# A change to a kernel

A Trainium2 kernel in raw Bass. Each change is traced through the code before it is run; then its result is given, and at the end why.

## The inputs

From the reference program:

~~~python
kernel_name = 'mk_adaln_d1_jaxref_r4_0a29e5'
_drawn_inputs = setup_inputs
def setup_inputs(seed: int=0):
    np.random.seed(seed)
    _w = jnp.asarray
    def _L0_attn_setup():
        import jax, jax.numpy as jnp
        import numpy as np
        B, C, L = (64, 128, 1024)
        key = jax.random.key(seed)
        x = jax.random.normal(key, (B, C, L), dtype=jnp.float32)
        return {'x': x}
    _L0_attn_in = _L0_attn_setup()
    def _L0_ffn_setup():
        import jax, jax.numpy as jnp
        import numpy as np
        D_MODEL = 1024
        D_FF = 2752
        key = jax.random.key(seed)
        k1, k2, k3, k4 = jax.random.split(key, 4)
        x = jax.random.normal(k1, (2, 512, D_MODEL), dtype=jnp.float32)
        W_gate = jax.random.normal(k2, (D_FF, D_MODEL), dtype=jnp.float32) * D_MODEL ** (-0.5)
        W_up = jax.random.normal(k3, (D_FF, D_MODEL), dtype=jnp.float32) * D_MODEL ** (-0.5)
        W_down = jax.random.normal(k4, (D_MODEL, D_FF), dtype=jnp.float32) * D_FF ** (-0.5)
        return {'x': x, 'W_gate': W_gate, 'W_up': W_up, 'W_down': W_down}
    _L0_ffn_in = _L0_ffn_setup()
    _L0_c = _w((lambda *s: np.random.randn(*s).astype(np.float32) * 0.05)(2, 1024))
    _L0_wmod = _w((lambda *s: np.random.randn(*s).astype(np.float32) * 0.05)(1024, 6 * 1024) * 1024 ** (-0.5))
    _d = {'L0_attn_x': _L0_attn_in['x'], 'L0_ffn_W_gate': _L0_ffn_in['W_gate'], 'L0_ffn_W_up': _L0_ffn_in['W_up'], 'L0_ffn_W_down': _L0_ffn_in['W_down'], 'L0_c': _L0_c, 'L0_wmod': _L0_wmod}
    _x0 = _d['L0_attn_x']
    _d['L0_attn_x'] = jax.random.normal(jax.random.fold_in(jax.random.key(seed), 1), (2, 2048, 1024), dtype=_x0.dtype)
    del _x0
    return _d
def setup_inputs(seed=0):
    import zlib
    import numpy as np
    out = dict(_drawn_inputs(seed))
    spreads = {}
    factors = {}
    for name, (base, spread) in spreads.items():
        noise = np.random.default_rng([zlib.crc32(name.encode()), seed]).standard_normal(out[name].shape)
        drawn = base * np.exp(spread * noise) if base else spread * noise
        out[name] = jnp.asarray(drawn.astype(out[name].dtype))
    for name, factor in factors.items():
        out[name] = (out[name] * factor).astype(out[name].dtype)
    return out
~~~

## The kernel

This version passes the check below. Parts that the changes do not touch are left out, as marked.

~~~python
import numpy as np
import concourse.bass as bass
from concourse import mybir
from concourse.alu_op_type import AluOpType as ALU
F32 = mybir.dt.float32
F32R = mybir.dt.float32r
ACT = mybir.ActivationFunctionType
P = 128
NB = 2
D = 1024
C = 2048
F = 2752
KD = D // P
CC = 256
T = NB * CC
NCH = C // CC
NPAIR = NCH // 2
NMOD = 6
FT = F // P
TAIL = F - FT * P
# ... lines 21 to 25 left out
GU = 2 * KD * P
GUT = KD * P
DN = HT * P
NGU = FT + 1
NDN = 2 * KD
NSLOT = NGU + NDN
P_DN0 = HALF0
P_GU1 = P_DN0 + KD
P_TAIL = P_GU1 + HALF1
P_DN1 = P_TAIL + 1
# ... lines 36 to 49 stand in the diff
def build(nc, x, wgu, wgut, wdn, cT, eye, wmod, out):
    base = (nc.sbuf_base + 63) // 64 * 64
    K = 1024
    def sb(name, shape, dt, at):
        return nc.alloc_sbuf_tensor_at(name, [P] + shape, dt, offset=base + at)
    xbuf = [sb("xbuf0", [2, KD, NB, CC], F32, 32 * K), sb("xbuf1", [2, KD, NB, CC], F32, 64 * K)]
    dbuf = [sb("dbuf0", [2, KD, NB, CC], F32, 96 * K), sb("dbuf1", [2, KD, NB, CC], F32, 0)]
    x2_next = sb("x2_next", [KD, NB, CC], F32, 0)
    h_next = sb("h_next", [KD, NB, CC], F32, 16 * K)
    h_hi = sb("h_hi", [HT, T], F32R, 32 * K)
    h_lo = sb("h_lo", [HT, T], F32R, 54 * K)
# ... lines 61 to 71 stand in the diff
    at = [180 * K]
    def small(name, shape, dt=F32):
        size = int(np.prod(shape)) * 4
        t = sb(name, shape, dt, at[0])
        at[0] += (size + 31) // 32 * 32
# ... lines 77 to 93 stand in the diff
    xs = small("xs", [5, KD])
    mod = small("mod", [NMOD, NB, KD])
    ca1 = small("ca1", [NB, KD])
    cb1 = small("cb1", [NB, KD])
    gate_a = small("gate_a", [2, NB, KD])
    gate_t = small("gate_t", [2, NB, KD])
    score = small("score", [NB, NB, KD])
    prob = small("prob", [NB, NB, KD])
# ... lines 102 to 116 stand in the diff
    sem = nc.alloc_semaphore
# ... lines 118 to 133 stand in the diff
    silu_done, h_hi_done, h_ready = sem("silu_done"), sem("h_hi_done"), sem("h_ready")
    xn_hi_ready, xn_ready = sem("xn_hi_ready"), sem("xn_ready")
# ... lines 136 to 143 stand in the diff
        return ap[:, None, :].broadcast_to([P, n, T])
    def tok(ap):
        return ap.rearrange("p k b c -> p k (b c)")
    def kind_of(p):
        if p < P_DN0:
            return "gu", p, GU
        if p < P_GU1:
            return "dn", p - P_DN0, DN
        if p < P_TAIL:
            return "gu", p - KD, GU
        if p == P_TAIL:
            return "tail", FT, GUT
        return "dn", p - P_DN1 + KD, DN
    STEPS = []
    for first, end in ((0, 2), (2, P_DN0), (P_DN0, P_GU1), (P_GU1, P_TAIL), (P_TAIL, P_DN1), (P_DN1, P_DN1 + 1), (P_DN1 + 1, NSLOT)):
# ... lines 159 to 163 left out
        for first, n, per in STEPS:
# ... lines 165 to 170 left out
    block = nc.Block()
    with block as block:
        @block.sync
        def _(sp):
            def load_part(w):
                if w >= WM_RING:
                    sp.wait_ge(mod_done, w - WM_RING + 1)
                sp.dma_start(wm[w % WM_RING][:], wmod[w]).then_inc(wm_loaded[w % WM_RING], 16)
            def load_pair(a):
                if a >= 2:
                    sp.wait_ge(centred, 4 * (a - 1))
                chunk = 2 * ((a + 1) % NPAIR)
                for h in range(2):
                    sp.dma_start(tok(xbuf[a % 2][:, h]), x[chunk + h].rearrange("p (k t) -> p k t", k=KD)).then_inc(
# ... lines 185 to 197 stand in the diff
                if not (isinstance(e, int) and e == 0 and isinstance(ahead, int) and p < 2):
                    sp.wait_ge(lo_ready, e * NSLOT + ahead + (p - 1))
                if kind == "gu":
                    src = wgu[bass.ds(ahead + n, 1), :, :]
                elif kind == "tail":
                    src = wgut[0:1, :, :]
# ... lines 204 to 214 stand in the diff
                sp.dma_start(out[bass.ds(e, 1), :, bass.ds((ahead + m) * T, T)].rearrange("o p t -> (o p) t"),
                             acc[:, bass.ds(ahead + m, 1), :, :].rearrange("p o b c -> p (o b c)")).then_inc(out_stored, 16)
            def chunk(e, last):
                def one(p, ahead):
# ... lines 219 to 222 left out
                    if p == 1 and not last:
                        sp.wait_ge(next_free, e + 1)
                        sp.dma_start(x2_next[:].rearrange("p k b c -> p (k b c)"),
                                     x[bass.ds(e + 1, 1), :, :].rearrange("o p w -> (o p) w")).then_inc(next_x, 16)
                        sp.dma_start(stat1.rearrange("p s t -> p (s t)"),
                                     stats_dram[bass.ds(e + 1, 1), :, :].rearrange("o s t -> o (s t)").broadcast_to(
                                         [P, 2 * T])).then_inc(next_stat, 16)
# ... lines 230 to 232 left out
                chunk(e, False)
            chunk(NCH - 1, True)
            sp.wait_ge(out_stored, 16 * KD * NCH)
        @block.gpsimd
# ... lines 237 to 259 stand in the diff
                def pause(sem_, value):
                    pool.wait_ge(sem_, value)
                    pool.sem_inc(pool_passed, 1)
                def link(ins):
                    ins.then_inc(pool_chain, 1)
                    count[0] += 1
                    pause(pool_chain, e * total + (chain0 + count[0]))
# ... lines 267 to 278 left out
                hk, xk = tok(h_next), tok(x2_next)
                for k in range(KD):
                    link(g.tensor_tensor(hk[:, k, :], xk[:, k, :], stat1[:, 0, :], ALU.subtract))
                    link(g.tensor_tensor(hk[:, k, :], hk[:, k, :], stat1[:, 1, :], ALU.mult))
                    for n in range(NB):
                        cols = slice(n * CC, (n + 1) * CC)
# ... lines 285 to 300 left out
                for k in range(KD):
# ... lines 302 to 304 left out
                    else:
                        link(g.tensor_tensor(pool_sq, hk[:, k, :], hk[:, k, :], ALU.mult))
                        ins = g.tensor_tensor(pool_acc, pool_acc, pool_sq, ALU.add)
# ... lines 308 to 321 left out
            pool.wait_ge(coef_ready, 1)
# ... lines 323 to 327 left out
            pool.wait_ge(out_stored, (NCH - 1) * 16 * KD)
            for k in range(KD):
                g.tensor_copy(tok(acc)[:, k, :], tok(x2_next)[:, k, :]).then_inc(acc_ready, 1)
        @block.scalar
# ... lines 332 to 345 stand in the diff
                    act.wait_ge(mean_mm, t * 4 + (2 * u + h + 3))
                    act.wait_ge(mean_saved[u], t * 16 + 16)
                    s.mul(mean[:, u, h, :], ps_mean[h], 1.0 / D).then_inc(mean_ready, 1)
                def save(u, which, rows, ready, saved):
                    act.wait_ge(ready, t * 4 + (2 * u + 4))
                    chunk = t * 4 + 2 if u == 0 else t * -4 + 4
                    s.dma_start(stats_dram[bass.ds(chunk, 2), which, :].rearrange("(o h) t -> o h t", o=1),
                                rows[0:1, u]).then_inc(saved[u], 16)
                def square(u, h, js):
# ... lines 355 to 371 stand in the diff
                            n = 2 * u * KD + NB * k + b
                            act.wait_ge(xhat_ready, t * (4 * KD) + (n + 1))
                            act.wait_ge(sqsum_done, t * (4 * KD) + (4 * KD + n - 1))
                            s.activation(junk_a[:, b], dbuf[u][:, :, k, b, :], ACT.Square,
# ... lines 376 to 421 stand in the diff
                act.wait_ge(raw_loaded[r], e * (8 * NSLOT) + 8 * ahead + (16 * (p // 2) + 16))
# ... lines 423 to 430 stand in the diff
                    kind, n, _ = kind_of(p)
                    if kind != "dn":
                        rows = P if kind == "gu" else TAIL
                        act.wait_ge(slot_done, e * NSLOT + ahead + (p + 1))
                        act.wait_ge(gu_bank_free, e * NGU + ahead + (n + 1))
                        s.activation(sg[n % 2][0:rows, :], ps_gate[n % 2][0:rows, :], ACT.Silu).then_inc(silu_done, 1)
                    if not (last and p + 2 >= NSLOT):
                        split_hi(p + 2, ahead, e)
                    if p == P_GU1 - 1 and not last:
                        act.wait_ge(stat2_mm, e * 2 + 1)
                        s.mul(mean2, ps_mean2, 1.0 / D).then_inc(mean2_ready, 1)
                    if p == P_TAIL - 2 and not last:
                        act.wait_ge(stat2_mm, e * 2 + 2)
                        s.activation(std2, ps_var2, ACT.Sqrt, bias=eps_t[:, 0:1], scale=1.0 / D).then_inc(std2_ready, 1)
                    if p == P_DN1 and not last:
                        act.wait_ge(h_next_ready, e + 1)
                        for k in range(KD):
                            s.copy(xn_hi[:, k, :], tok(h_next)[:, k, :]).then_inc(xn_hi_ready, 1)
# ... lines 449 to 451 left out
            chunk(NCH - 1, True)
        @block.vector
        def _(dve):
            v = nc.vector
# ... lines 456 to 476 stand in the diff
                                               rstd[:, u, :, b * CC:(b + 1) * CC], ALU.mult, ALU.mult,
                                               accum_out=part[:, u, b, k:k + 1]).then_inc(xhat_ready, 1)
                def cross(u, k):
                    n = KD * u + k
                    dve.wait_ge(xhat_ready, t * (4 * KD) + NB * (n + 1))
                    dve.wait_ge(cross_done, t * (2 * KD) + (2 * KD + n - 1))
                    v.tensor_tensor_reduce(junk_v[:, k % 2], dbuf[u][:, :, k, 0, :], dbuf[u][:, :, k, 1, :], 1.0, 0.0, ALU.mult,
                                           ALU.add, accum_out=part[:, u, 4, k:k + 1]).then_inc(cross_done, 1)
                centre(0, 0)
# ... lines 486 to 494 stand in the diff
                for u in range(2):
                    dve.wait_ge(rstd_ready, t * 4 + (2 * u + 4))
                    for k in range(KD):
# ... lines 498 to 505 stand in the diff
                ins.then_inc(dve_chain, 1)
# ... lines 507 to 523 stand in the diff
            link(v.tensor_tensor(xs[:], sums[:, 0], sums[:, 1], ALU.add))
            sa = mod[:, 0]
            w0, w1, w2, w3, w4 = (t_[:] for t_ in tmp)
# ... lines 527 to 543 left out
            for m in range(NB):
                ins = v.tensor_tensor(score[:, :, m], score[:, :, m], w0, ALU.subtract)
# ... lines 546 to 550 left out
            for m in range(NB):
                ins = v.tensor_tensor(prob[:, :, m], prob[:, :, m], w1, ALU.mult)
            link(ins)
            ga = gate_a[:, 0]
            for n in range(NB):
                v.scalar_tensor_tensor(att[:, n, n], prob[:, n, n], 1.0, ga[:, n], ALU.add, ALU.mult)
                ins = v.tensor_tensor(att[:, n, 1 - n], prob[:, n, 1 - n], ga[:, n], ALU.mult)
            link(ins)
            for n in range(NB):
                v.tensor_tensor(coef[:, 0, n], att[:, n, n], ca1[:, n], ALU.mult)
                v.tensor_tensor(coef[:, 1, n], att[:, n, 1 - n], ca1[:, 1 - n], ALU.mult)
                v.tensor_tensor(w2[:, n], att[:, n, n], sa[:, n], ALU.mult)
                ins = v.tensor_tensor(w3[:, n], att[:, n, 1 - n], sa[:, 1 - n], ALU.mult)
# ... lines 564 to 569 stand in the diff
                    ins = v.scalar_tensor_tensor(u_0[:, k, n, :], xhat_0[:, k, 1 - n, :], coef[:, 1, n, k:k + 1],
                                                 u_0[:, k, n, :], ALU.mult, ALU.add)
                link(ins)
# ... lines 573 to 587 stand in the diff
                    cols = slice(n * CC, (n + 1) * CC)
                    ins = v.scalar_tensor_tensor(xn_lo[:, k, cols], d_0[:, k, n, :], mod[:, 3, n, k:k + 1],
                                                 xn_hi[:, k, cols].bitcast(F32), ALU.add, ALU.subtract)
                ins.then_inc(xn_ready, 1)
# ... lines 592 to 613 stand in the diff
                    kind, n, _ = kind_of(p)
                    if kind == "gu":
                        i = n if n < HALF0 else n - HALF0
                        tile = bass.ds(ahead + i, 1)
                        dve.wait_ge(silu_done, e * NGU + ahead + (n + 1))
                        dve.wait_ge(h_ready, e * NGU + ahead + (n + 1))
                        v.tensor_tensor(prod[:], ps_up[n % 2], sg[n % 2][:], ALU.mult).then_inc(gu_bank_free, 1)
                        dve.wait_ge(gu_bank_free, e * NGU + ahead + (n + 3))
                        v.tensor_scalar(h_hi[:, tile, :].rearrange("p o t -> p (o t)"), prod[:], 1.0, None,
                                        ALU.mult).then_inc(h_hi_done, 1)
                        dve.wait_ge(h_hi_done, e * NGU + ahead + (n + 1))
                        v.tensor_tensor(h_lo[:, tile, :].rearrange("p o t -> p (o t)"), prod[:],
                                        h_hi[:, tile, :].rearrange("p o t -> p (o t)").bitcast(F32),
                                        ALU.subtract).then_inc(h_ready, 1)
# ... lines 628 to 637 left out
                    else:
# ... lines 639 to 642 left out
                        for b in range(NB):
                            tile = acc[:, bass.ds(ahead + m, 1), b, :].rearrange("p o c -> p (o c)")
                            ins = v.scalar_tensor_tensor(tile, ps_y[n % 2][:, b * CC:(b + 1) * CC],
# ... lines 646 to 652 left out
                    if p == P_DN1 and not last:
                        for k in range(KD):
                            dve.wait_ge(xn_hi_ready, e * KD + (KD + k + 1))
                            v.tensor_tensor(xn_lo[:, k, :], tok(h_next)[:, k, :], xn_hi[:, k, :].bitcast(F32),
                                            ALU.subtract).then_inc(xn_ready, 1)
# ... lines 658 to 662 left out
        def _(pe):
            mm = nc.tensor.matmul
            pe.wait_ge(ones_ready, 1)
# ... lines 666 to 691 stand in the diff
                    pe.wait_ge(x_loaded[u][h], t * 16 + 16)
                    pe.wait_ge(mean_ready, t * 4 + (i + 1))
                    for k in range(PRE, KD):
                        mm(ps_mean[h], ones[:], tok(xbuf[u][:, h])[:, k, :], start=k == PRE, stop=False)
# ... lines 696 to 737 stand in the diff
                pe.wait_ge(lo_ready, e * NSLOT + ahead + (p + 1))
                pe.wait_ge(gu_bank_free, e * NGU + ahead + (n + 1))
                for j, bank in enumerate((ps_gate[n % 2], ps_up[n % 2]) if kind == "gu" else (ps_gate[n % 2],)):
# ... lines 741 to 748 left out
            def down(p, ahead, e):
                _, n, _ = kind_of(p)
                half = n // KD
                r = p % 2
                bank = ps_y[n % 2]
# ... lines 754 to 796 left out
def kernel(L0_attn_x, L0_ffn_W_gate, L0_ffn_W_up, L0_ffn_W_down, L0_c, L0_wmod):
# ... lines 798 to 805 left out
    halves = [np.stack(blocks[:HALF0]), np.stack(blocks[HALF0:])]
    dn = np.stack([h.reshape(HT, P, KD, P).transpose(2, 1, 0, 3) for h in halves])
    arrays = {
        "x": chunks_of(xin),
        "wgu": np.ascontiguousarray(gu).reshape(FT, P, GU),
# ... lines 811 to 817 stand in the diff
    args = [nc.dram_tensor(n, a.shape, mybir.dt.from_np(a.dtype), kind="ExternalInput").ap() for n, a in arrays.items()]
    out = nc.dram_tensor("out", (NCH, P, KD * T), F32, kind="ExternalOutput").ap()
    build(nc, *args, out)
# ... lines 821 to 823 left out
~~~

## The check

Each version is built for the chip and then run in the instruction-level simulator with its race detector on. The run must end, and the outputs must be finite and agree with the reference within bounds. A version can fail by a data race, a semaphore race, a deadlock, NaN or inf, wrong values, a read of memory that it has not written, or a refusal by the build. The simulator fills memory that was never written with NaN and refuses most reads of bytes that still belong to an earlier tile.

## Change 1, to the kernel above

~~~diff
--- before.py
+++ after.py
@@ -36,14 +36,17 @@
 assert NSLOT == P_DN1 + KD and NSLOT % 2 == 0 and NGU % 2 == 0
 WPART = 256
 NPART = NMOD * D // WPART
-LPP = WPART // P
 WM_RING = 3
-WM_BODY = 6
-TSL = T // P
+BLOCK = 512
+NCOL = BLOCK // P
+GROUP = [6, 6, 8, 4]
+FIRST = [sum(GROUP[:i]) for i in range(len(GROUP))]
+ROWS = [n * WPART // BLOCK * NB for n in GROUP]
 SQ_PER = 2
 NSQ = KD // SQ_PER
-PRE = KD // 2
-assert NPAIR % 2 == 0 and WM_BODY % WM_RING == 0 and WM_BODY * NPAIR // 2 * 2 == NPART and NMOD % 2 == 0
+PRE = 6
+SQ_PRE = 3
+assert NPAIR == 4 and sum(GROUP) == NPART and 2 * WPART == BLOCK and GROUP[0] == GROUP[1] == 2 * WM_RING
 EPS = 1e-5
 GATE_MIN = 0.25
 SCORE_SCALE = float(np.float32(1.0) / np.sqrt(np.float32(C)))
@@ -61,11 +64,12 @@
     xn_hi = sb("xn_hi", [KD, T], F32R, 76 * K)
     xn_lo = sb("xn_lo", [KD, T], F32R, 92 * K)
     acc = sb("acc", [KD, NB, CC], F32, 108 * K)
-    wm = [sb(f"wm{r}", [KD, WPART], F32, (128 + 8 * r) * K) for r in range(WM_RING)]
-    w_hi = [sb(f"w_hi{r}", [GU], F32R, (124 + 8 * r) * K) for r in range(2)]
-    w_lo = [sb(f"w_lo{r}", [GU], F32R, (140 + 8 * r) * K) for r in range(2)]
-    w_raw = [sb(f"w_raw{r}", [GU], F32, (156 + 8 * r) * K) for r in range(2)]
-    mean = sb("mean", [2, 2, T], F32, 164 * K)
+    w_hi = [sb(f"w_hi{r}", [GU], F32R, (124 + 24 * r) * K) for r in range(2)]
+    w_lo = [sb(f"w_lo{r}", [GU], F32R, (132 + 24 * r) * K) for r in range(2)]
+    w_raw = [sb(f"w_raw{r}", [GU], F32, (140 + 24 * r) * K) for r in range(2)]
+    mean = sb("mean", [2, 2, T], F32, 128 * K)
+    sq_pair = sb("sq_pair", [2, T], F32, 136 * K)
+    wm = [sb(f"wm{r}", [KD, WPART], F32, (148 + 8 * r) * K) for r in range(WM_RING)]
     sq = sb("sq", [2, SQ_PER, T], F32, 172 * K)
     sg = [sb(f"sg{r}", [T], F32, (172 + 2 * r) * K) for r in range(2)]
     prod = sb("prod", [T], F32, 176 * K)
@@ -77,17 +81,13 @@
         return t
     presum = small("presum", [2, T])
     rstd = small("rstd", [2, 2, T])
-    scratch = small("scratch", [2, T])
+    std = small("std", [2, T])
     junk_a = small("junk_a", [2, 2, CC])
     junk_v = small("junk_v", [2, 2, CC])
     ones = small("ones", [P])
-    ident = small("ident", [P])
-    std_col = small("std_col", [2, 2, TSL])
-    r_col = small("r_col", [2, 2, TSL])
-    std2_col = small("std2_col", [TSL])
-    r2_col = small("r2_col", [TSL])
+    eye_t = small("eye_t", [max(ROWS)])
     ct = small("ct", [KD, NB])
-    silu_c = small("silu_c", [KD, NB])
+    silu_pad = small("silu_pad", [KD, 2 * max(ROWS) - NB])
     eps_t = small("eps_t", [1])
     part = small("part", [2, 5, KD])
     sums = small("sums", [2, 5, KD])
@@ -102,15 +102,16 @@
     tmp = [small(f"tmp{i}", [NB, KD]) for i in range(5)]
     att = small("att", [NB, NB, KD])
     coef = small("coef", [3, NB, KD])
+    mod_rows = [presum[:, i, :] for i in range(2)]
     pool_u, pool_v = presum[:, 0, :], presum[:, 1, :]
-    pool_acc, pool_sq = scratch[:, 0, :], scratch[:, 1, :]
+    pool_acc, pool_sq = std[:, 0, :], std[:, 1, :]
     stat1 = junk_a[:].rearrange("p r h c -> p r (h c)")
     mean2, std2, rstd2 = rstd[:, 0, 0, :], rstd[:, 0, 1, :], rstd[:, 1, 0, :]
     x_0, xhat_0, u_0, d_0 = xbuf[1][:, 0], dbuf[1][:, 0], xbuf[0][:, 0], xbuf[0][:, 1]
     assert base + at[0] <= nc.sbuf_usable_end, (base + at[0], nc.sbuf_usable_end)
     ps = nc.alloc_psum_tensor("ps", [P, 8, T], F32)
-    ps_mean, ps_rstd = [ps[:, 0, :], ps[:, 1, :]], [ps[:, 2, :], ps[:, 3, :]]
-    ps_mod, ps_var = [ps[:, 4, :], ps[:, 5, :]], [ps[:, 6, 0:TSL], ps[:, 7, 0:TSL]]
+    ps_mean, ps_var = [ps[:, 0, :], ps[:, 1, :]], [ps[:, 6, :], ps[:, 7, :]]
+    ps_rows, ps_mod = [ps[:, 4, :], ps[:, 5, :], ps[:, 3, :], ps[:, 5, :]], [ps[:, 2, :], ps[:, 4, :], ps[:, 2, :]]
     ps_gate, ps_up, ps_y = [ps[:, 0, :], ps[:, 1, :]], [ps[:, 2, :], ps[:, 3, :]], [ps[:, 4, :], ps[:, 5, :]]
     ps_mean2, ps_var2 = ps[:, 6, :], ps[:, 7, :]
     stats_dram = nc.dram_tensor("stats", [NCH, 2, T], F32, kind="Internal").ap()
@@ -118,16 +119,19 @@
     c_loaded, eye_loaded, eps_ready, ones_ready = sem("c_loaded"), sem("eye_loaded"), sem("eps_ready"), sem("ones_ready")
     x_loaded = [[sem(f"x_loaded{u}{h}") for h in range(2)] for u in range(2)]
     presum_ready, mean_mm, mean_ready = sem("presum_ready"), sem("mean_mm"), sem("mean_ready")
-    centred, sq_ready, sq_used = sem("centred"), sem("sq_ready"), sem("sq_used")
-    std_ready, r_col_ready, rstd_mm, rstd_ready = sem("std_ready"), sem("r_col_ready"), sem("rstd_mm"), sem("rstd_ready")
+    centred, sq_ready, sq_added = sem("centred"), sem("sq_ready"), sem("sq_added")
+    sq_pair_used, sum_done = sem("sq_pair_used"), sem("sum_done")
+    std_ready, rstd_ready = sem("std_ready"), sem("rstd_ready")
     mean_saved, rstd_saved = ([sem(f"{w}_saved{u}") for u in range(2)] for w in ("mean", "rstd"))
     xhat_ready, sqsum_done, cross_done = sem("xhat_ready"), sem("sqsum_done"), sem("cross_done")
     wm_loaded = [sem(f"wm_loaded{r}") for r in range(WM_RING)]
-    silu_ready, mod_done = sem("silu_ready"), sem("mod_done")
+    silu_zeroed, silu_ready, mod_done = sem("silu_zeroed"), sem("silu_ready"), sem("mod_done")
+    rows_copied, mod_ready = sem("rows_copied"), sem("mod_ready")
     sums_ready = sem("sums_ready")
     shifted, exp_done, coef_ready = sem("shifted"), sem("exp_done"), sem("coef_ready")
     u0_ready, x20_ready, d20_ready, t20_ready = sem("u0_ready"), sem("x20_ready"), sem("d20_ready"), sem("t20_ready")
     dve_chain, pool_chain, pool_passed = sem("dve_chain"), sem("pool_chain"), sem("pool_passed")
+    pe_passed = sem("pe_passed")
     raw_loaded = [sem(f"raw_loaded{r}") for r in range(2)]
     hi_ready, lo_ready, slot_done = sem("hi_ready"), sem("lo_ready"), sem("slot_done")
     gu_bank_free, y_bank_free = sem("gu_bank_free"), sem("y_bank_free")
@@ -136,8 +140,7 @@
     next_free, next_x, next_stat = sem("next_free"), sem("next_x"), sem("next_stat")
     acc_ready, out_stored = sem("acc_ready"), sem("out_stored")
     sum2_ready, sq2_ready, stat2_mm = sem("sum2_ready"), sem("sq2_ready"), sem("stat2_mm")
-    mean20_mm, std20_ready, r20_ready, rstd20_mm = (
-        sem("mean20_mm"), sem("std20_ready"), sem("r20_ready"), sem("rstd20_mm"))
+    sq20_ready, sq20_used, mean20_mm, std20_ready = sem("sq20_ready"), sem("sq20_used"), sem("mean20_mm"), sem("std20_ready")
     mean2_ready, std2_ready, rstd2_ready, h_next_ready = (
         sem("mean2_ready"), sem("std2_ready"), sem("rstd2_ready"), sem("h_next_ready"))
     def bc(ap, n):
@@ -185,13 +188,11 @@
                         x_loaded[a % 2][h], 16)
             load_pair(0)
             sp.dma_start(ct[:], cT).then_inc(c_loaded, 16)
-            sp.dma_start(ident[:], eye).then_inc(eye_loaded, 16)
+            sp.dma_start(eye_t[0:max(ROWS), :], eye).then_inc(eye_loaded, 16)
             for a in range(1, NPAIR):
                 load_pair(a)
                 for w in range(WM_RING * (a - 1), WM_RING * a):
                     load_part(w)
-            for w in range(WM_RING * (NPAIR - 1), NPART):
-                load_part(w)
             def load_slot(p, ahead, e):
                 kind, n, size = kind_of(p % NSLOT)
                 r = p % 2
@@ -204,11 +205,16 @@
                 else:
                     src = wdn[bass.ds(ahead + n, 1), :, :]
                 sp.dma_start(w_raw[r][:, 0:size], src.rearrange("o p w -> (o p) w")).then_inc(raw_loaded[r], 16)
+            for w in range(WM_RING * (NPAIR - 1), FIRST[3]):
+                load_part(w)
+            load_slot(0, 0, 0)
+            for w in range(FIRST[3], NPART):
+                load_part(w)
+            sp.wait_ge(mod_done, NPART)
+            load_slot(1, 0, 0)
             for u in range(2):
                 sp.wait_ge(mean_saved[u], 16 + 16 * (NPAIR // 2))
                 sp.wait_ge(rstd_saved[u], 16 + 16 * (NPAIR // 2))
-            load_slot(0, 0, 0)
-            load_slot(1, 0, 0)
             def store(p, ahead, e):
                 m = p - P_DN1
                 sp.wait_ge(y_bank_free, e * NDN + ahead + (2 + KD + m + 1))
@@ -237,23 +243,39 @@
         def _(pool):
             g = nc.gpsimd
             g.memset(ones[:], 1.0).then_inc(ones_ready, 1)
-            per_half = PRE - 1
+            g.memset(silu_pad[:], 0.0).then_inc(silu_zeroed, 1)
+            pool.sem_inc(sq_added, 1)
+            links_of = PRE - 2
             with pool.Fori(0, NPAIR // 2) as t:
-                for u in range(2):
-                    for h in range(2):
-                        done = t * (4 * (per_half - 1)) + (2 * u + h) * (per_half - 1)
-                        pool.wait_ge(x_loaded[u][h], t * 16 + 16)
-                        pool.wait_ge(mean_mm, t * 4 + (2 * u + h + 1))
-                        xk = tok(xbuf[u][:, h])
-                        for k in range(1, PRE):
-                            ins = g.tensor_tensor(presum[:, h, :], xk[:, 0, :] if k == 1 else presum[:, h, :], xk[:, k, :],
-                                                  ALU.add)
-                            if k < PRE - 1:
-                                ins.then_inc(pool_chain, 1)
-                                pool.wait_ge(pool_chain, done + k)
-                            else:
-                                ins.then_inc(presum_ready, 1)
-            chain0 = NPAIR * 2 * (per_half - 1)
+                def presums(u, h):
+                    i = 2 * u + h
+                    pool.wait_ge(x_loaded[u][h], t * 16 + 16)
+                    pool.wait_ge(mean_mm, t * 4 + (i + 1))
+                    xk = tok(xbuf[u][:, h])
+                    for k in range(1, PRE):
+                        ins = g.tensor_tensor(presum[:, h, :], xk[:, 0, :] if k == 1 else presum[:, h, :], xk[:, k, :], ALU.add)
+                        if k < PRE - 1:
+                            ins.then_inc(pool_chain, 1)
+                            pool.wait_ge(pool_chain, t * (4 * links_of) + (i * links_of + k))
+                        else:
+                            ins.then_inc(presum_ready, 1)
+                def add_squares(u, h):
+                    i = 2 * u + h
+                    for j in range(SQ_PRE):
+                        m = i * SQ_PRE + j
+                        pool.wait_ge(sq_ready, t * (4 * NSQ) + (i * NSQ + j + 1))
+                        pool.wait_ge(sq_pair_used, t * (4 * SQ_PRE) + (m + 1))
+                        g.tensor_tensor(sq_pair[:, m % 2, :], sq[:, j % 2, 0, :], sq[:, j % 2, 1, :], ALU.add).then_inc(
+                            sq_added, 1)
+                presums(0, 0)
+                presums(0, 1)
+                presums(1, 0)
+                add_squares(0, 0)
+                presums(1, 1)
+                add_squares(0, 1)
+                add_squares(1, 0)
+                add_squares(1, 1)
+            chain0 = NCH * links_of
             def chunk(e, first):
                 count = [0]
                 total = chunk_links
@@ -332,14 +354,14 @@
         def _(act):
             s = nc.scalar
             act.wait_ge(c_loaded, 16)
-            s.activation(silu_c[:], ct[:], ACT.Silu).then_inc(silu_ready, 1)
+            act.wait_ge(silu_zeroed, 1)
+            s.activation(silu_pad[:, :, max(ROWS) - NB:max(ROWS)], ct[:], ACT.Silu).then_inc(silu_ready, 1)
             act.wait_ge(eps_ready, 1)
             for u in range(2):
                 act.sem_inc(mean_saved[u], 16)
                 act.sem_inc(rstd_saved[u], 16)
             act.sem_inc(mean_ready, 2)
             act.sem_inc(std_ready, 2)
-            act.sem_inc(rstd_ready, 2)
             act.sem_inc(sqsum_done, 4 * KD)
             with act.Fori(0, NPAIR // 2) as t:
                 def copy_mean(u, h):
@@ -355,17 +377,17 @@
                     i = 2 * u + h
                     for j in js:
                         act.wait_ge(centred, t * 8 + (2 * i + j * 2 // NSQ + 1))
-                        act.wait_ge(sq_used, t * (4 * NSQ) + (i * NSQ + j + 1))
+                        if j == 1:
+                            act.wait_ge(sum_done, t * 4 + (i + 1))
+                        else:
+                            act.wait_ge(sq_added, t * (4 * SQ_PRE) + (i * SQ_PRE + max(0, j - 1) + 1))
                         s.activation(sq[:, j % 2], tok(dbuf[u][:, h])[:, j * SQ_PER:(j + 1) * SQ_PER, :], ACT.Square).then_inc(
                             sq_ready, 1)
                 def root(u, h):
-                    act.wait_ge(sq_used, t * (4 * NSQ) + ((2 * u + h + 1) * NSQ + 2))
-                    s.activation(std_col[:, u, h], ps_var[h], ACT.Sqrt, bias=eps_t[:, 0:1], scale=1.0 / D).then_inc(
-                        std_ready, 1)
-                def spread(u, h):
-                    act.wait_ge(rstd_mm, t * 4 + (2 * u + h + 1))
-                    act.wait_ge(rstd_saved[u], t * 16 + 16)
-                    s.copy(rstd[:, u, h, :], ps_rstd[h]).then_inc(rstd_ready, 1)
+                    i = 2 * u + h
+                    act.wait_ge(sum_done, t * 4 + (i + 2))
+                    act.wait_ge(rstd_ready, t * 4 + (i + 1))
+                    s.activation(std[:, h, :], ps_var[h], ACT.Sqrt, bias=eps_t[:, 0:1], scale=1.0 / D).then_inc(std_ready, 1)
                 def square_sums(u, ks):
                     for k in ks:
                         for b in range(NB):
@@ -376,46 +398,36 @@
                                          accum_out=part[:, u, 2 + b, k:k + 1]).then_inc(sqsum_done, 1)
                 first, second = range(NSQ // 2), range(NSQ // 2, NSQ)
                 copy_mean(0, 0)
-                for u, h in ((0, 0), (0, 1), (1, 0), (1, 1)):
-                    square(u, h, first)
-                    if h == 0:
-                        copy_mean(u, 1)
-                        save(u, 0, mean, mean_ready, mean_saved)
-                    elif u == 0:
-                        copy_mean(1, 0)
-                    else:
-                        spread(0, 0)
-                        spread(0, 1)
-                    square(u, h, second)
-                    root(u, h)
+                square(0, 0, first)
+                copy_mean(0, 1)
+                save(0, 0, mean, mean_ready, mean_saved)
+                square(0, 0, second)
+                square(0, 1, first)
+                copy_mean(1, 0)
+                root(0, 0)
+                square(0, 1, second)
+                square(1, 0, first)
+                copy_mean(1, 1)
+                save(1, 0, mean, mean_ready, mean_saved)
+                root(0, 1)
+                square(1, 0, second)
+                square(1, 1, first)
+                root(1, 0)
+                square(1, 1, second)
+                root(1, 1)
                 save(0, 1, rstd, rstd_ready, rstd_saved)
-                square_sums(0, range(KD // 2))
-                spread(1, 0)
-                spread(1, 1)
+                square_sums(0, range(KD))
                 save(1, 1, rstd, rstd_ready, rstd_saved)
-                square_sums(0, range(KD // 2, KD))
                 square_sums(1, range(KD))
+            def copy_rows(i):
+                act.wait_ge(mod_done, FIRST[i] + GROUP[i])
+                if i >= 2:
+                    act.wait_ge(mod_ready, i - 1)
+                s.copy(mod_rows[i % 2][0:ROWS[i], :], ps_rows[i][0:ROWS[i], :]).then_inc(rows_copied, 1)
+            copy_rows(0)
+            copy_rows(1)
             act.wait_ge(shifted, 1)
             s.activation(prob[:], score[:], ACT.Exp).then_inc(exp_done, 1)
-            act.wait_ge(coef_ready, 1)
-            for k in range(KD):
-                for n in range(NB):
-                    ins = s.activation(u_0[:, k, n, :], xhat_0[:, k, n, :], ACT.Identity,
-                                       bias=coef[:, 2, n, k:k + 1], scale=coef[:, 0, n, k:k + 1])
-                ins.then_inc(u0_ready, 1)
-            for j in range(NSQ):
-                n = NCH * NSQ + j
-                act.wait_ge(d20_ready, 1 + j * 2 // NSQ)
-                act.wait_ge(sq_used, n + 1)
-                s.activation(sq[:, j % 2], tok(d_0)[:, j * SQ_PER:(j + 1) * SQ_PER, :], ACT.Square).then_inc(sq_ready, 1)
-            act.wait_ge(sq_used, (NCH + 1) * NSQ + 2)
-            s.activation(std2_col[:], ps_var[1], ACT.Sqrt, bias=eps_t[:, 0:1], scale=1.0 / D).then_inc(std20_ready, 1)
-            for k in range(KD):
-                act.wait_ge(t20_ready, k + 1)
-                for n in range(NB):
-                    ins = s.activation(xn_hi[:, k, n * CC:(n + 1) * CC], d_0[:, k, n, :], ACT.Identity,
-                                       bias=mod[:, 3, n, k:k + 1])
-                ins.then_inc(xn_hi_ready, 1)
             def split_hi(p, ahead, e):
                 _, _, size = kind_of(p % NSLOT)
                 r = p % 2
@@ -423,8 +435,30 @@
                 if p >= 2:
                     act.wait_ge(slot_done, e * NSLOT + ahead + (p - 1))
                 s.copy(w_hi[r][:, 0:size], w_raw[r][:, 0:size]).then_inc(hi_ready, 1)
-            act.wait_ge(mod_done, NPART)
+            act.wait_ge(coef_ready, 1)
+            for k in range(KD):
+                for n in range(NB):
+                    ins = s.activation(u_0[:, k, n, :], xhat_0[:, k, n, :], ACT.Identity,
+                                       bias=coef[:, 2, n, k:k + 1], scale=coef[:, 0, n, k:k + 1])
+                ins.then_inc(u0_ready, 1)
+            for u in range(2):
+                act.wait_ge(mean_saved[u], 16 + 16 * (NPAIR // 2))
             split_hi(0, 0, 0)
+            copy_rows(2)
+            for j in range(NSQ):
+                act.wait_ge(d20_ready, 1 + j * 2 // NSQ)
+                if j >= 2:
+                    act.wait_ge(sq20_used, j - 1)
+                s.activation(sq[:, j % 2], tok(d_0)[:, j * SQ_PER:(j + 1) * SQ_PER, :], ACT.Square).then_inc(sq20_ready, 1)
+            act.wait_ge(sq20_used, NSQ)
+            s.activation(std2, ps_var2, ACT.Sqrt, bias=eps_t[:, 0:1], scale=1.0 / D).then_inc(std20_ready, 1)
+            for k in range(KD):
+                act.wait_ge(t20_ready, k + 1)
+                for n in range(NB):
+                    ins = s.activation(xn_hi[:, k, n * CC:(n + 1) * CC], d_0[:, k, n, :], ACT.Identity,
+                                       bias=mod[:, 3, n, k:k + 1])
+                ins.then_inc(xn_hi_ready, 1)
+            copy_rows(3)
             split_hi(1, 0, 0)
             def chunk(e, last):
                 def one(p, ahead):
@@ -456,21 +490,23 @@
             v.memset(eps_t[:], EPS).then_inc(eps_ready, 1)
             v.memset(sums[:], 0.0).then_inc(sums_ready, 1)
             v.memset(part[:], 0.0).then_inc(sums_ready, 1)
+            dve.sem_inc(rstd_ready, 2)
             dve.sem_inc(cross_done, 2 * KD)
             dve.wait_ge(sums_ready, 2)
             with dve.Fori(0, NPAIR // 2) as t:
-                def centre(u, h, halves=(0, 1)):
+                def centre(u, h):
                     i = 2 * u + h
                     dve.wait_ge(mean_ready, t * 4 + (i + 3))
                     dve.wait_ge(sqsum_done, t * (4 * KD) + 2 * KD * (u + 1))
                     dve.wait_ge(cross_done, t * (2 * KD) + KD * (u + 1))
-                    for q in halves:
+                    for q in range(2):
                         ks = slice(q * KD // 2, (q + 1) * KD // 2)
                         v.tensor_tensor(tok(dbuf[u][:, h])[:, ks], tok(xbuf[u][:, h])[:, ks], bc(mean[:, u, h, :], KD // 2),
                                         ALU.subtract).then_inc(centred, 1)
                 def invert(u, h):
                     dve.wait_ge(std_ready, t * 4 + (2 * u + h + 3))
-                    v.reciprocal(r_col[:, u, h], std_col[:, u, h]).then_inc(r_col_ready, 1)
+                    dve.wait_ge(rstd_saved[u], t * 16 + 16)
+                    v.reciprocal(rstd[:, u, h, :], std[:, h, :]).then_inc(rstd_ready, 1)
                 def normalise(u, k):
                     for b in range(NB):
                         v.scalar_tensor_tensor(dbuf[u][:, :, k, b, :], dbuf[u][:, :, k, b, :], 1.0,
@@ -486,9 +522,8 @@
                 centre(0, 1)
                 centre(1, 0)
                 invert(0, 0)
-                centre(1, 1, (0,))
+                centre(1, 1)
                 invert(0, 1)
-                centre(1, 1, (1,))
                 dve.wait_ge(sums_ready, t + 2)
                 v.tensor_tensor(sums[:], sums[:], part[:], ALU.add).then_inc(sums_ready, 1)
                 dve.wait_ge(sums_ready, t + 3)
@@ -498,8 +533,8 @@
                         normalise(u, k)
                         if k:
                             cross(u, k - 1)
-                        if u == 0 and k in (1, 2):
-                            invert(1, k - 1)
+                        if u == 0 and k in (2, 4):
+                            invert(1, (k - 2) // 2)
                     cross(u, KD - 1)
             links = [0]
             def link(ins):
@@ -507,17 +542,20 @@
                 links[0] += 1
                 dve.wait_ge(dve_chain, links[0])
             half = NMOD // 2
-            def modulation(j):
-                scale1 = (ca1, cb1)[j]
-                dve.wait_ge(mod_done, (j + 1) * NPART // 2)
-                link(v.tensor_copy(mod[:, half * j:half * (j + 1)],
-                                   ps_mod[j][:, 0:half * KD * NB].rearrange("p (i k b) -> p i b k", i=half, k=KD)))
-                v.tensor_scalar(scale1[:], mod[:, half * j + 1], 1.0, None, ALU.add)
+            def take(turned, bank, rows, first, last):
+                dve.wait_ge(mod_ready, turned)
+                columns = bank[:, 0:NCOL * rows].rearrange("p (c i b n) -> p i n b c", c=NCOL, b=D // BLOCK, n=NB)
+                for i in range(first, last):
+                    ins = v.tensor_copy(mod[:, i].rearrange("p n (b c) -> p n b c", c=NCOL), columns[:, i - first])
+                link(ins)
+            def gate(j):
                 link(v.tensor_scalar(gate_t[:, j], mod[:, half * j + 2], 0.0, 2.0, ALU.is_ge, ALU.mult))
                 link(v.tensor_scalar(gate_t[:, j], gate_t[:, j], -1.0, None, ALU.add))
                 link(v.tensor_tensor(gate_a[:, j], mod[:, half * j + 2], gate_t[:, j], ALU.mult))
                 link(v.scalar_tensor_tensor(gate_a[:, j], gate_a[:, j], GATE_MIN, gate_t[:, j], ALU.max, ALU.mult))
-            modulation(0)
+            take(2, ps_mod[0], ROWS[0] + ROWS[1], 0, half)
+            v.tensor_scalar(ca1[:], mod[:, 1], 1.0, None, ALU.add)
+            gate(0)
             dve.wait_ge(sqsum_done, (NPAIR + 2) * 2 * KD)
             dve.wait_ge(cross_done, (NPAIR + 2) * KD)
             link(v.tensor_tensor(sums[:], sums[:], part[:], ALU.add))
@@ -564,6 +602,12 @@
             link(ins)
             v.tensor_tensor(coef[:, 2], w2, w3, ALU.add).then_inc(coef_ready, 1)
             dve.wait_ge(coef_ready, 1)
+            def split_lo(p, ahead, e):
+                _, _, size = kind_of(p % NSLOT)
+                r = p % 2
+                dve.wait_ge(hi_ready, e * NSLOT + ahead + (p + 1))
+                v.tensor_tensor(w_lo[r][:, 0:size], w_raw[r][:, 0:size], w_hi[r][:, 0:size].bitcast(F32),
+                                ALU.subtract).then_inc(lo_ready, 1)
             for k in range(KD):
                 dve.wait_ge(u0_ready, k + 1)
                 for n in range(NB):
@@ -573,15 +617,18 @@
                 v.tensor_tensor(acc[:, k], u_0[:, k], x_0[:, k], ALU.add).then_inc(x20_ready, 1)
             dve.wait_ge(x20_ready, KD)
             v.nop().then_inc(next_free, 1)
-            modulation(1)
             dve.wait_ge(mean20_mm, 1)
             for q in range(2):
                 ks = slice(q * KD // 2, (q + 1) * KD // 2)
                 v.scalar_tensor_tensor(tok(d_0)[:, ks], bc(ps_mean2, KD // 2), -1.0 / D, tok(acc)[:, ks], ALU.mult,
                                        ALU.add).then_inc(d20_ready, 1)
+            take(3, ps_mod[1], ROWS[2], half, half + 2)
+            link(v.tensor_scalar(cb1[:], mod[:, half + 1], 1.0, None, ALU.add))
+            split_lo(0, 0, 0)
             dve.wait_ge(std20_ready, 1)
-            v.reciprocal(r2_col[:], std2_col[:]).then_inc(r20_ready, 1)
-            dve.wait_ge(rstd20_mm, 1)
+            for u in range(2):
+                dve.wait_ge(rstd_saved[u], 16 + 16 * (NPAIR // 2))
+            link(v.reciprocal(rstd2, std2))
             def low(k):
                 dve.wait_ge(xn_hi_ready, k + 1)
                 for n in range(NB):
@@ -592,22 +639,17 @@
             for k in range(KD):
                 for n in range(NB):
                     ins = v.scalar_tensor_tensor(d_0[:, k, n, :], d_0[:, k, n, :], cb1[:, n, k:k + 1],
-                                                 ps_rstd[0][:, n * CC:(n + 1) * CC], ALU.mult, ALU.mult)
+                                                 rstd2[:, n * CC:(n + 1) * CC], ALU.mult, ALU.mult)
                 ins.then_inc(t20_ready, 1)
                 if k:
                     low(k - 1)
             low(KD - 1)
+            take(4, ps_mod[2], ROWS[3], half + 2, 2 * half)
+            gate(1)
             dve.sem_inc(gu_bank_free, 2)
             dve.sem_inc(y_bank_free, 2)
             dve.sem_inc(h_ready, 1)
             dve.sem_inc(acc_ready, KD)
-            def split_lo(p, ahead, e):
-                _, _, size = kind_of(p % NSLOT)
-                r = p % 2
-                dve.wait_ge(hi_ready, e * NSLOT + ahead + (p + 1))
-                v.tensor_tensor(w_lo[r][:, 0:size], w_raw[r][:, 0:size], w_hi[r][:, 0:size].bitcast(F32),
-                                ALU.subtract).then_inc(lo_ready, 1)
-            split_lo(0, 0, 0)
             split_lo(1, 0, 0)
             def chunk(e, last):
                 def one(p, ahead):
@@ -666,26 +708,22 @@
             pe.wait_ge(silu_ready, 1)
             pe.wait_ge(eye_loaded, 16)
             pe.sem_inc(mean_mm, 2)
-            pe.sem_inc(sq_used, 2)
-            def modulate(r, bank, col):
-                for l in range(LPP):
-                    for k in range(KD):
-                        ins = mm(bank[:, bass.ds(col + l * NB, NB)], wm[r][:, k, l * P:(l + 1) * P], silu_c[:, k, :],
-                                 start=k == 0, stop=k == KD - 1)
+            pe.sem_inc(sq_pair_used, 2)
+            pe.sem_inc(sum_done, 1)
+            def modulate(r, bank, j, group):
+                rows, block, cols = ROWS[group], j // 2, slice(j % 2 * WPART, (j % 2 + 1) * WPART)
+                start = max(ROWS) - NB - block * NB
+                for k in range(KD):
+                    ins = mm(bank[0:rows, cols], silu_pad[:, k, start:start + rows], wm[r][:, k, :],
+                             start=j == k == 0, stop=j == GROUP[group] - 1 and k == KD - 1)
                 ins.then_inc(mod_done, 1)
-            def sum_squares(bank, t, i):
-                for j in range(NSQ):
-                    pe.wait_ge(sq_ready, t * (4 * NSQ) + (i * NSQ + j + 1))
-                    for k in range(SQ_PER):
-                        for c in range(TSL):
-                            ins = mm(bank[:, c:c + 1], sq[:, j % 2, k, c * P:(c + 1) * P], ones[:, 0:1],
-                                     start=j == k == c == 0, stop=j == NSQ - 1 and k == SQ_PER - 1 and c == TSL - 1)
-                    ins.then_inc(sq_used, 1)
-                return ins
-            def spread(bank, col):
-                for c in range(TSL):
-                    ins = mm(bank[:, c * P:(c + 1) * P], col[:, c:c + 1].broadcast_to([P, P]), ident[:], start=True, stop=True)
-                return ins
+            def turn(group, bank, rows, at):
+                pe.wait_ge(rows_copied, group + 1)
+                n = ROWS[group]
+                for c in range(NCOL):
+                    ins = mm(bank[:, c * rows + at:c * rows + at + n], mod_rows[group % 2][0:n, c * P:(c + 1) * P],
+                             eye_t[0:n, 0:n], start=True, stop=True)
+                ins.then_inc(mod_ready, 1)
             with pe.Fori(0, NPAIR // 2) as t:
                 def means(u, h):
                     i = 2 * u + h
@@ -696,42 +734,53 @@
                     pe.wait_ge(presum_ready, t * 4 + (i + 1))
                     mm(ps_mean[h], ones[:], presum[:, h, :], start=False, stop=True).then_inc(mean_mm, 1)
                 def variances(u, h):
-                    pe.wait_ge(std_ready, t * 4 + (2 * u + h + 1))
-                    sum_squares(ps_var[h], t, 2 * u + h)
-                def rows(u):
-                    for h in range(2):
-                        i = 2 * u + h
-                        pe.wait_ge(r_col_ready, t * 4 + (i + 1))
-                        pe.wait_ge(rstd_ready, t * 4 + (i + 1))
-                        spread(ps_rstd[h], r_col[:, u, h]).then_inc(rstd_mm, 1)
-                def parts(j0):
-                    for j in range(j0, j0 + WM_BODY // 3):
-                        pe.wait_ge(wm_loaded[j % WM_RING], t * (16 * (WM_BODY // WM_RING)) + (16 * (j // WM_RING) + 16))
-                        modulate(j % WM_RING, ps_mod[0], t * (WM_BODY * LPP * NB) + j * LPP * NB)
+                    i = 2 * u + h
+                    pe.wait_ge(std_ready, t * 4 + (i + 1))
+                    for j in range(SQ_PRE):
+                        m = i * SQ_PRE + j
+                        pe.wait_ge(sq_added, t * (4 * SQ_PRE) + (m + 2))
+                        mm(ps_var[h], ones[:], sq_pair[:, m % 2, :], start=j == 0, stop=False).then_inc(sq_pair_used, 1)
+                    pe.wait_ge(sq_ready, t * (4 * NSQ) + (i + 1) * NSQ)
+                    mm(ps_var[h], ones[:], sq[:, 1, 0, :], start=False, stop=False)
+                    mm(ps_var[h], ones[:], sq[:, 1, 1, :], start=False, stop=True).then_inc(sum_done, 1)
+                def parts(first):
+                    bank = ps[:, bass.ds(t + 4, 1), :].rearrange("p o c -> p (o c)")
+                    for j in range(first, first + 2):
+                        pe.wait_ge(wm_loaded[j % WM_RING], t * 32 + (16 * (j // WM_RING) + 16))
+                        pe.sem_inc(pe_passed, 1)
+                        modulate(j % WM_RING, bank, j, 0)
                 means(0, 0)
                 means(0, 1)
+                means(1, 0)
                 variances(0, 0)
-                means(1, 0)
+                means(1, 1)
+                parts(0)
                 variances(0, 1)
-                means(1, 1)
-                rows(0)
-                parts(0)
+                parts(2)
                 variances(1, 0)
                 variances(1, 1)
-                parts(WM_BODY // 3)
-                rows(1)
-                parts(2 * WM_BODY // 3)
-            with pe.Fori(0, NPART // 2 // WM_RING) as t:
-                for r in range(WM_RING):
-                    pe.wait_ge(wm_loaded[r], t * 16 + (16 * (NPART // 2 // WM_RING) + 16))
-                    modulate(r, ps_mod[1], t * (WM_RING * LPP * NB) + r * LPP * NB)
+                parts(4)
+            def parts(group, js):
+                for j in js:
+                    w = FIRST[group] + j
+                    pe.wait_ge(wm_loaded[w % WM_RING], 16 * (w // WM_RING) + 16)
+                    modulate(w % WM_RING, ps_rows[group], j, group)
+            parts(2, range(GROUP[2] // 2))
+            turn(0, ps_mod[0], ROWS[0] + ROWS[1], 0)
+            turn(1, ps_mod[0], ROWS[0] + ROWS[1], ROWS[0])
+            parts(2, range(GROUP[2] // 2, GROUP[2]))
             for k in range(KD):
                 pe.wait_ge(x20_ready, k + 1)
                 ins = mm(ps_mean2, ones[:], tok(acc)[:, k, :], start=k == 0, stop=k == KD - 1)
             ins.then_inc(mean20_mm, 1)
-            sum_squares(ps_var[1], NPAIR // 2, 0)
-            pe.wait_ge(r20_ready, 1)
-            spread(ps_rstd[0], r2_col[:]).then_inc(rstd20_mm, 1)
+            turn(2, ps_mod[1], ROWS[2], 0)
+            for j in range(NSQ):
+                pe.wait_ge(sq20_ready, j + 1)
+                for k in range(SQ_PER):
+                    ins = mm(ps_var2, ones[:], sq[:, j % 2, k, :], start=j == k == 0, stop=j == NSQ - 1 and k == SQ_PER - 1)
+                ins.then_inc(sq20_used, 1)
+            parts(3, range(GROUP[3]))
+            turn(3, ps_mod[2], ROWS[3], 0)
             def gate_up(p, ahead, e):
                 kind, n, _ = kind_of(p)
                 r = p % 2
@@ -811,7 +860,7 @@
         "wgut": np.ascontiguousarray(gut).reshape(1, P, GUT),
         "wdn": np.ascontiguousarray(dn).reshape(NDN, P, DN),
         "cT": np.ascontiguousarray(c.reshape(NB, KD, P).transpose(2, 1, 0)),
-        "eye": np.eye(P, dtype=np.float32),
+        "eye": np.eye(max(ROWS), dtype=np.float32),
         "wmod": np.ascontiguousarray(wmod.reshape(KD, P, NPART, WPART).transpose(2, 1, 0, 3)),
     }
     nc = bacc.Bacc("TRN2", target_bir_lowering=False, num_devices=1)
~~~

### Trace

**Step 1. Hunks in order.**
- Constants: `GROUP = [6, 6, 8, 4]`, so `FIRST = [0, 6, 12, 20]` and `ROWS = [6, 6, 8, 4]`; `PRE = 6`, `SQ_PRE = 3`.
- SBUF map: w_hi0 124-132K, w_lo0 132-140, w_raw0 140-148, w_hi1 148-156, w_lo1 156-164, w_raw1 164-172; mean 128-136, sq_pair 136-140, wm 148-172.
- Small tensors: `std`, `eye_t`, `silu_pad`; column forms removed; `mod_rows` aliases `presum`.
- PSUM: `ps_rows` on banks 4, 5, 3, 5; `ps_mod` on 2, 4, 2; `ps_var` on 6, 7.
- Semaphores: `sq_added`, `sq_pair_used`, `sum_done`, `rows_copied`, `mod_ready`, `sq20_*`; `sq_used` and the column semaphores go.
- SP: slot 0 is loaded before the last weight parts, and slot 1 after `mod_done` 24; the `mean_saved`/`rstd_saved` waits now follow both.
- GpSimd: adds pairs of squares. ScalarE: `root` on full rows, `copy_rows`, split of slot 0 moved up, `std2` used in the prologue. VectorE: full-row reciprocals, `take`, `gate`, `split_lo(0)` moved up, `rstd2` used. TensorE: row-form modulation, `turn`, new variances.

**Step 2. Modulation shapes.** `silu_pad` has 14 columns with silu at 6:8. For rows 6 and block 0, 1, 2, `start` is 6, 4, 2, so silu lands on rows 0, 2, 4 and the slice ends at 12 or less. For rows 8, block 3 starts at 0. `start=j == k == 0` clears the written-bits of bank × quadrant once; j=1 then overwrites columns 256:512 where bits are clear, and later blocks add zeros or values. That agrees with the zero-region rule the Trainium skill gives under "PSUM — Partial Sum Buffer". The zeros are ordered by `act.wait_ge(silu_zeroed, 1)`.

**Step 3. Turn and take.** `turn` multiplies `mod_rows[0:n, 128 columns]` by `eye_t[0:n, 0:n]`, giving [128, n] at column c*rows+at. Rows 0-5 from group 0 and 6-11 from group 1 make blocks 0-5. The view `(c i b n)` with c=4, b=2, n=2 reads row i*4+b*2+n, as it should, and `(b c)` is k. Each turn uses its own start, which clears bits but not data, so nothing is lost.

**Step 4. Bank reuse.** Can bank 5 be overwritten by parts(3) before group 1 is copied out? `turn(1)` waited for `rows_copied` 2, earlier on TensorE. Bank 4 for `turn(2)` follows the same wait. Bank 2 for `turn(3)` follows `x20_ready`, which follows the linked `take(2, ...)`. The main loop's banks wait for `gu_bank_free` and `y_bank_free`, raised after the linked `take(4, ...)`.

**Step 5. Square ring.** With one initial `sq_added`, j=2 waits 3i+2 (the add of j=0), j=3 waits 3i+3 (the add of j=1), and j=0 waits 3i+1 (all earlier adds). j=1 waits `sum_done` i+1, with one initial, so the direct matmul reads of `sq[:, 1]` in i-1 are over. `sq_pair` slot m waits m+1 with two initial, so m-2 was used; TensorE waits m+2. For i=0, middle i=2 and i=7 (t=1, i=3) the counts fit: the last wait on `sum_done` is 4+5 = 9 = 1+8.

**Step 6. Progress in the first trip.** TensorE's means(1,1) needs GpSimd's presums(1,1), which follows add_squares(0,0). That add's m=2 needs `sq_pair_used` 3, raised by the first matmul of variances(0,0), which precedes means(1,1). copy_mean(1,0) follows square(0,1,first), whose j=1 needs `sum_done` 2, met by variances(0,0). centre(1,1) needs copy_mean(1,1), which needs variances(0,1); that one needs square(0,1,second), issued earlier. root(1,0) needs `rstd_ready` 3, from invert(0,0), before centre(1,1). No cycle.

**Step 7. Weight loads.** Part 3 waits `mod_done` 1 and follows load_pair(2), which waits `centred` 4; both come before parts(2) on TensorE. t=1 asks ring 0 for 32+16 = 48, the third load (w=6). load_slot(0) follows part 19, which waits `mod_done` 17; those parts follow turns 0 and 1, whose rows ScalarE copied before it needs `raw_loaded`. load_slot(1) waits `mod_done` 24, so wm2 at 164-172 is free.

**Step 8. Early split of slot 0.** w_hi0 covers 124-132, so dbuf0's tail and `mean` for u=0. ScalarE has `coef_ready`, which follows all crosses, and waits `mean_saved[u]` at 48 for both u. w_lo0 covers mean u=1 and `sq_pair`; VectorE gets there through `hi_ready`, and TensorE's last pair read precedes the last `sum_done`, seen by `root`. Ordered.

**Step 9. The second aliasing: `std2`.** The kept line reads `mean2, std2, rstd2 = rstd[:, 0, 0, :], rstd[:, 0, 1, :], rstd[:, 1, 0, :]`. The prologue now writes it: `s.activation(std2, ps_var2, ACT.Sqrt, ...)`, after only `act.wait_ge(sq20_used, NSQ)`. Who else touches `rstd[:, 0, 1, :]`? `save(0, 1, rstd, rstd_ready, rstd_saved)` starts a DMA from `rows[0:1, u]`, here `rstd[0:1, 0]`, both h, so the row h=1 in partition 0 is a source. In t=1 that DMA raises `rstd_saved[0]` from 32 to 48. Does ScalarE wait for 48 first?

ScalarE's waits after its loop are `mod_done`, `mod_ready`, `shifted`, `coef_ready`, `mean_saved`, `raw_loaded[0]`, `d20_ready` and `sq20_used`. `mean_saved` belongs to other DMAs, issued before the rstd save. The old `spread` held `act.wait_ge(rstd_saved[u], t * 16 + 16)`; it is removed, and even it covered only the previous trip.

**Step 10. An indirect route?** VectorE's `invert(0, h)` in t=1 waits `rstd_saved[0]` at 32, the t=0 save. Its wait for 48 stands after `dve.wait_ge(std20_ready, 1)`, therefore after the write of `std2`. `d20_ready` comes earlier on VectorE than that wait. TensorE and GpSimd wait on no `rstd_saved`. SP waits for 48 after load_slot(1), and slot 0, the only slot ScalarE has consumed by then, was loaded before. No path reaches ScalarE.

That ScalarE issued the DMA itself does not help: the "DMA: Bandwidth & Descriptors" page of the Trainium skill says the ordering a kernel author has is the completion semaphore. The read of `rstd[0:1, 0, 1, :]` and the write of `std2` are unordered.

**Step 11. Remaining places.** `rstd2` is written by VectorE after its own waits for 48, so it is safe. `mod_rows` aliases `pool_u` and `pool_v`; GpSimd reuses them in its chunk, whose first waits are left out, so that is not judged here. `copy_rows(2)` waits `mod_ready` 1 and `copy_rows(3)` waits 2, so `turn` has read the previous rows.

**Step 12. Weighing.** Values should be right in time order, since the save is issued long before the Sqrt, and no deadlock was found. The one fault is the prologue write of `std2` over a row that the last u=0 rstd save may still be reading: a DMA source against an engine write with no semaphore between. The absence of order holds on every schedule, so the race detector is expected to report it. The forecast is a data race.

Verdict before the run: it fails with a data race (chance of passing: 10 in 100).

### Result

The version failed with a data race.

~~~text
RaceCondition: Single-core race (core 0)
WRITE(rstd_76) without proper synchronization with prior op READ(rstd_76) that updates rstd_saved0 to 48, but this WRITE only waited on rstd_saved0 >= 32. The prior op is SDMA packets on HWDGE queue of Activation (qActDynamicHW) engines 0,1 (#6 on engine 0).
Prior Instruction I-1768 : ACT DMACopy out=[dt.float32@stats_set:R[Activation_tmp_1766][[1024, 2], [1, 1], [1, 512]], R64[Activation_bcreg1_lo:Activation_bcreg1_hi]] in=[dt.float32@rstd_76_set:[[2048, 1], [512, 2], [1, 512]], R64[Activation_bcreg1_lo:Activation_bcreg1_hi]] queue=qActDynamicHW mode=Copy oob_is_err=True cce_op=AluOpType.bypass single_packet=False ant_dge_precooked=False  update:S[rstd_saved0]+=16
Current Instruction I-2040 : ACT Activation wait:S[sq20_used]>=4 out=[dt.float32@rstd_76_set+512:[[2048, 128], [1, 512]]] in=[dt.float32@ps_set+3584:[[4096, 128], [1, 512]], dt.float32@eps_t_84_set:[[1, 128], [1, 1]], 0.0009765625, 0] func=ActivationFunctionType.Sqrt  update:S[std20_ready]++1
~~~

## Trying a fix

Steps 9 and 10 found this: I-1768 is the u=0 rstd save that raises `rstd_saved0` to 48, I-2040 the prologue Sqrt into `std2`, with only 32 known through `invert`. ScalarE needs its own wait for 48; `rstd2` already has both waits on VectorE.

~~~diff
--- before.py
+++ after.py
@@ -452,4 +452,5 @@
                 s.activation(sq[:, j % 2], tok(d_0)[:, j * SQ_PER:(j + 1) * SQ_PER, :], ACT.Square).then_inc(sq20_ready, 1)
             act.wait_ge(sq20_used, NSQ)
+            act.wait_ge(rstd_saved[0], 16 + 16 * (NPAIR // 2))
             s.activation(std2, ps_var2, ACT.Sqrt, bias=eps_t[:, 0:1], scale=1.0 / D).then_inc(std20_ready, 1)
             for k in range(KD):
~~~

The count is 16 initial plus two saves of 16, so 48 means that the last read of `rstd[0:1, 0]` is over before `std2` is written. The save depends only on `rstd_ready` from the ended loop, so no cycle arises. `mean2` comes later on ScalarE and is covered too. What remains is a second hidden race, for instance over `presum` or `std` in GpSimd's chunk, whose first waits are left out. Chance of passing: 85 in 100.

The patched version passed the check.

The run confirms that the wait for 48 before the Sqrt closes the reported pair and that no further fault shows in the simulator; the patched version was not run on a chip. It cures the fault, with only a wait on the u=0 semaphore added. It gives up the overlap of that save with the Sqrt. VectorE's own u=0 wait before `rstd2` is now covered through `std20_ready`; its u=1 wait is still needed. The hidden race that the forecast allowed for over `presum` or `std`, a guess at left-out lines, did not appear.

## Why change 1 failed

By the DMA page of the Trainium skill, the ordering a kernel author has is the completion semaphore; the check's message applies this to the save's read of `rstd` and the write of `std2`. Before the change the prologue Sqrt wrote `std2_col`, and `std2` was first used after SP's waits for both saves, which preceded both slot loads.

A chip has the same unordered pair: a late DMA could store standard deviations in place of reciprocals. That is not run, and the save's early issue makes it unlikely.

The trace in hindsight. The forecast of a data race was right. Steps 9 and 10 decided it, and they hold. The recounts hold too: `silu_pad` has 14 columns, the last `sum_done` wait is 9, part 19 waits for 17, and slot 1 for 24.

Step 10's words on GpSimd rest partly on left-out lines, though the message bears them out. Step 11 left open the reuse of `mod_rows` as `pool_u` and `pool_v`; the patched version keeps it and the check raised nothing there. The trace named no second fault, and the run of the patched version showed none.

To carry over. When a change moves the first write of an aliased buffer earlier or to another engine, check that the writing engine itself, or a semaphore chain reaching it, has waited for the full completion count of every earlier DMA that reads those bytes.
